# A change to a kernel

A Trainium2 kernel in raw Bass. Each change is traced through the code before it is run; then its result is given, and at the end why.

## The inputs

From the reference program:

~~~python
kernel_name = 'mk_prb_d1_jaxref_r4_3783dc'
_drawn_inputs = setup_inputs
def setup_inputs(seed: int=0):
    np.random.seed(seed)
    _w = jnp.asarray
    def _L0_attn_setup():
        import jax, jax.numpy as jnp
        import numpy as np
        DIM = 256
        H = 16
        HD = DIM // H
        BS = 64
        SPARSITY = 0.95
        SCALE = HD ** (-0.5)
        key = jax.random.key(seed)
        k1, k2, k3 = jax.random.split(key, 3)
        B, N = (2, 512)
        x = jax.random.normal(k1, (B, N, DIM), jnp.float32)
        qkv_w = jax.random.normal(k2, (3 * DIM, DIM), jnp.float32) * DIM ** (-0.5)
        proj_w = jax.random.normal(k3, (DIM, DIM), jnp.float32) * DIM ** (-0.5)
        proj_b = jnp.zeros((DIM,), jnp.float32)
        return {'x': x, 'qkv_w': qkv_w, 'proj_w': proj_w, 'proj_b': proj_b}
    _L0_attn_in = _L0_attn_setup()
    def _L0_ffn_setup():
        import jax, jax.numpy as jnp
        import numpy as np
        B, S, D = (2, 512, 256)
        E, K, F = (16, 2, 128)
        FS = 256
        key = jax.random.key(seed)
        ks = jax.random.split(key, 8)
        def w(k, shape, fan_in):
            return jax.random.normal(k, shape, jnp.float32) / np.sqrt(fan_in).astype(np.float32)
        return {'x': jax.random.normal(ks[0], (B, S, D), jnp.float32), 'Wr': w(ks[1], (D, E), D), 'Wg': w(ks[2], (E, D, F), D), 'Wu': w(ks[3], (E, D, F), D), 'Wd': w(ks[4], (E, F, D), F), 'Sg': w(ks[5], (D, FS), D), 'Su': w(ks[6], (D, FS), D), 'Sd': w(ks[7], (FS, D), FS)}
    _L0_ffn_in = _L0_ffn_setup()
    _d = {'L0_attn_x': _L0_attn_in['x'], 'L0_attn_qkv_w': _L0_attn_in['qkv_w'], 'L0_attn_proj_w': _L0_attn_in['proj_w'], 'L0_attn_proj_b': _L0_attn_in['proj_b'], 'L0_ffn_Wr': _L0_ffn_in['Wr'], 'L0_ffn_Wg': _L0_ffn_in['Wg'], 'L0_ffn_Wu': _L0_ffn_in['Wu'], 'L0_ffn_Wd': _L0_ffn_in['Wd'], 'L0_ffn_Sg': _L0_ffn_in['Sg'], 'L0_ffn_Su': _L0_ffn_in['Su'], 'L0_ffn_Sd': _L0_ffn_in['Sd']}
    _x0 = _d['L0_attn_x']
    _d['L0_attn_x'] = jax.random.normal(jax.random.fold_in(jax.random.key(seed), 1), (16, 512, 256), dtype=_x0.dtype)
    del _x0
    return _d
def setup_inputs(seed=0):
    import zlib
    import numpy as np
    out = dict(_drawn_inputs(seed))
    spreads = {'L0_attn_proj_b': (0.0, 0.1)}
    factors = {}
    for name, (base, spread) in spreads.items():
        noise = np.random.default_rng([zlib.crc32(name.encode()), seed]).standard_normal(out[name].shape)
        drawn = base * np.exp(spread * noise) if base else spread * noise
        out[name] = jnp.asarray(drawn.astype(out[name].dtype))
    for name, factor in factors.items():
        out[name] = (out[name] * factor).astype(out[name].dtype)
    return out
~~~

## The kernel

This version passes the check below. Parts that the changes do not touch are left out, as marked.

~~~python
from contextlib import ExitStack
import concourse.bass as bass
from concourse import mybir
ALU = mybir.AluOpType
ACT = mybir.ActivationFunctionType
AX = mybir.AxisListType.X
F32 = mybir.dt.float32
F32R = mybir.dt.float32r
I32 = mybir.dt.int32
P = 128
MASKED = -float(2 ** 100)
LN_EPS = 1e-5
class Order:
    def __init__(self, engine, sem, base=0):
        self.engine, self.sem, self.base, self.n = engine, sem, base, 0
# ... lines 16 to 20 left out
def f32(ap):
    return ap.bitcast(F32)
class Shapes:
    def __init__(self, x, qkv_wT, Wr, Wg, Sg):
        self.B, self.N, self.D = x.shape
        self.T = self.B * self.N
        self.KD = self.D // P
        self.TB = self.N // P
# ... lines 29 to 31 left out
        self.H, self.HD = 16, self.D // 16
        self.BS = 64
        self.M = self.N // self.BS
# ... lines 35 to 38 left out
def phase_route(nc, sh, dram, keep):
    B, N, D, KD, TB, NT, E = sh.B, sh.N, sh.D, sh.KD, sh.TB, sh.NT, sh.E
    ST, M = sh.SLOT_TILES, sh.M
    with ExitStack() as ctx:
        def sb(name, shape, dt=F32):
            return ctx.enter_context(nc.sbuf_tensor(name, shape, dt))
        def ps(name, shape=(P, 512)):
            return ctx.enter_context(nc.psum_tensor(name, list(shape), F32))
        def sem(name):
            return ctx.enter_context(nc.semaphore(name))
# ... lines 49 to 75 left out
        before = sb("before", [P, P])
# ... lines 77 to 109 left out
        def _(sp):
# ... lines 111 to 115 left out
            def step(b, i, load):
                ready, at, nxt = sp.snap(b + 1), sp.snap(b), sp.snap(b + 2)
# ... lines 118 to 129 left out
        def route_pairs(order):
# ... lines 131 to 152 left out
            v.tensor_tensor(r["pairs"][:].rearrange("p (e t) -> p t e", e=E), r["hot0"][:], r["hot1"][:],
                            ALU.add).then_inc(pairs_ready, 1)
# ... lines 155 to 169 left out
            do(v.scalar_tensor_tensor(out=r["base"][:], in0=r["begin"][:], scalar=float(P), in1=ahead[:, :, 0],
                                      op0=ALU.mult, op1=ALU.subtract))
# ... lines 172 to 181 left out
                do(v.tensor_reduce(r["slot"][:, j, :], r["cand"][:], AX, ALU.add))
            do(v.tensor_copy(keep["slot"][:], r["slot"][:]))
# ... lines 184 to 193 left out
            Q, G, W = ST // 2, sh.GATE_LAG, sh.DOWN_LAG
# ... lines 195 to 203 left out
        def _(pool):
# ... lines 205 to 220 left out
            nc.gpsimd.affine_select(out=keep["ident"][:], in_=keep["ident"][:], compare_op=ALU.not_equal, fill=1.0,
                                    base=0, pattern=[[-1, P]], channel_multiplier=1).then_inc(ident_made, 1)
            nc.gpsimd.affine_select(out=before[:], in_=before[:], compare_op=ALU.is_gt, fill=0.0,
                                    base=0, pattern=[[1, P]], channel_multiplier=-1).then_inc(ident_made, 1)
# ... lines 225 to 335 left out
                nc.tensor.matmul(ps_before[c][:], before[:], route["pairs"][:, cols], start=True, stop=True)
                last = nc.tensor.matmul(ps_all[c][:], ones[:], route["pairs"][:, cols], start=True, stop=True)
# ... lines 338 to 365 left out
def past(b, n):
    return not isinstance(b, int) or b >= n
# ... lines 368 to 381 left out
def phase_shared(nc, sh, dram, keep):
    B, N, D, KD, TB, NT, FS = sh.B, sh.N, sh.D, sh.KD, sh.TB, sh.NT, sh.FS
    M, BS, H, HD = sh.M, sh.BS, sh.H, sh.HD
    HG = P // HD
    KF = FS // P
    with ExitStack() as ctx:
        def sb(name, shape, dt=F32):
            return ctx.enter_context(nc.sbuf_tensor(name, shape, dt))
        def sem(name):
            return ctx.enter_context(nc.semaphore(name))
        def two(name, shape, dt=F32):
            return [sb(f"{name}{i}", shape, dt) for i in range(2)]
# ... lines 394 to 405 left out
        hh = [two(f"sh_hh{f}_", [P, N], F32R) for f in range(KF)]
        hl = [two(f"sh_hl{f}_", [P, N], F32R) for f in range(KF)]
        ps_gu = [[ctx.enter_context(nc.psum_tensor(f"sh_ps_gu{f}{g}", [P, N], F32)) for g in range(2)]
# ... lines 409 to 430 stand in the diff
        x_here = [sem(f"sh_x_here{i}") for i in range(2)]
# ... lines 432 to 449 left out
        def _(sp):
            for g, w in enumerate((dram["Sg"], dram["Su"])):
                sp.dma_start(w_in[:, :, g, :], w.rearrange("(k p) f -> p k f", p=P)).then_inc(w_here, 16)
            sp.dma_start(wd_in[:], dram["Sd"].rearrange("(k p) d -> p k d", p=P)).then_inc(w_here, 16)
            sp.dma_start(bias[:], dram["proj_b"].broadcast_to([P, D])).then_inc(w_here, 16)
            sp.dma_start(qkv_in[:], dram["qkv_wT"].rearrange("(k p) d -> p k d", p=P)[:, :, 0:2 * D]).then_inc(qkv_here, 16)
            for i in range(2):
                sp.dma_start(x_in[i][:], one(x_tok[i:i + 1])).then_inc(x_here[i], 16)
            def store_x(b, i):
                ready, at = (b + 1, b) if isinstance(b, int) else (sp.snap(b + 1), sp.snap(b))
                sp.wait_ge(xh_ready, ready)
                sp.wait_ge(xl_ready, ready)
# ... lines 462 to 472 stand in the diff
                sp.dma_start(one(part_tok[bass.ds(at, 1)]), part[i][:]).then_inc(part_stored[i], 16)
            def load(b, i):
                used, at = (b - 1, b) if isinstance(b, int) else (sp.snap(b - 1), sp.snap(b))
                sp.wait_ge(xb_ready, used)
                sp.dma_start(x_in[i][:], one(x_tok[bass.ds(at, 1)])).then_inc(x_here[i], 16)
# ... lines 478 to 482 left out
            with sp.Fori(2, B // 2) as h:
                for i in range(2):
# ... lines 485 to 512 stand in the diff
            def step(h, i):
                if past(h, 2):
                    pool.wait_ge(in_table[i], (h // 2 if isinstance(h, int) else h_half[0]) * (2 * G * 16))
                nc.gpsimd.tensor_copy(stage_place[i][:], keep["place"][:, :, bass.ds(h * G, G)]).then_inc(staged, 1)
                nc.gpsimd.tensor_copy(stage_token[i][:], keep["token"][:, bass.ds(h * G, G)]).then_inc(staged, 1)
# ... lines 518 to 532 left out
            for i in range(2):
                pool.wait_ge(in_table[i], (S // 2) * 2 * G * 16)
        @block.scalar
        def _(act):
            act.wait_ge(w_here, 64)
            nc.scalar.copy(w_part[0][:], w_in[:])
            nc.scalar.copy(wd_part[0][:], wd_in[:]).then_inc(w_high, 1)
            def high_x(b, i, before):
                if past(b, 2):
# ... lines 542 to 554 stand in the diff
                    act.wait_ge(gs_ready, KF * b - KF + f + 1)
                nc.scalar.activation(th[f][:], ps_gu[f][0][:], ACT.Tanh, scale=0.5).then_inc(tanh_ready, 1)
            def high_h(b, i, f):
# ... lines 558 to 560 left out
                nc.scalar.copy(hh[f][i][:], hid[f][:]).then_inc(hh_ready, 1)
            def step(b, hb, i):
                if not isinstance(b, int) or b < B - 1:
                    high_x(b + 1, 1 - i, hb + i)
                for f in range(KF):
# ... lines 566 to 573 stand in the diff
            with act.Fori(2, B // 2 - 1) as h:
                for i in range(2):
# ... lines 576 to 596 stand in the diff
                order = Order(dve, select_order)
                dve.wait_ge(c_in_psum, 1)
                order.done(nc.vector.tensor_reduce(c_top[:], ps_c[:], AX, ALU.max))
                order.wait()
                order.done(nc.vector.tensor_tensor(kept[:], ps_c[:], c_top[:].unsqueeze(2).broadcast_to([P, B, M]), ALU.is_ge))
# ... lines 602 to 608 stand in the diff
                    dve.wait_ge(gu_in_psum, KF * b - KF)
                    dve.wait_ge(x_stored[i], 32 * before)
                nc.vector.tensor_tensor(xl[i][:], keep["xT"][:, :, bass.ds(b * N, N)], f32(xh[i][:]),
                                        ALU.subtract).then_inc(xl_ready, 1)
            def hidden(b, f):
                dve.wait_ge(tanh_ready, KF * b + f + 1)
                nc.vector.scalar_tensor_tensor(out=gs[f][:], in0=th[f][:], scalar=1.0, in1=ps_gu[f][0][:],
                                               op0=ALU.add, op1=ALU.mult).then_inc(gs_ready, 1)
# ... lines 617 to 620 left out
                nc.vector.scalar_tensor_tensor(out=hid[f][:], in0=gs[f][:], scalar=0.5, in1=ps_gu[f][1][:],
                                               op0=ALU.mult, op1=ALU.mult).then_inc(hid_ready, 1)
# ... lines 623 to 625 left out
            def add_bias(b, hb, i):
                dve.wait_ge(x_here[i], 16 * hb + 16)
                nc.vector.tensor_tensor(xb[i][:], x_in[i][:], bias[:].unsqueeze(1).broadcast_to([P, TB, D]),
                                        ALU.add).then_inc(xb_ready, 1)
            def take_out(b, hb, i):
                if past(b, 2):
                    dve.wait_ge(part_stored[i], 16 * hb)
# ... lines 633 to 661 left out
        def _(pe):
# ... lines 663 to 669 left out
            def block_scores():
                pe.wait_ge(sums_ready, 1)
# ... lines 672 to 678 stand in the diff
            def gate_up(b, i):
# ... lines 680 to 708 left out
def phase_experts(nc, sh, dram, keep):
    D, KD, E, F, ST = sh.D, sh.KD, sh.E, sh.F, sh.SLOT_TILES
# ... lines 711 to 713 left out
    with ExitStack() as ctx:
        def sb(name, shape, dt=F32):
            return ctx.enter_context(nc.sbuf_tensor(f"ex_{name}", shape, dt))
        def ps(name, shape):
            return ctx.enter_context(nc.psum_tensor(f"ex_{name}", shape, F32))
        def sem(name):
            return ctx.enter_context(nc.semaphore(f"ex_{name}"))
# ... lines 721 to 757 left out
        def _(sp):
# ... lines 759 to 770 left out
            def step(p, i):
                i = i % 2
                at = p * (2 * P) if isinstance(p, int) else sp.snap(p * (2 * P))
                ready = p + 1 if isinstance(p, int) else sp.snap(p + 1)
# ... lines 775 to 795 left out
        def _(act):
# ... lines 797 to 824 left out
            half = [None]
# ... lines 826 to 874 left out
        def _(pe):
# ... lines 876 to 914 left out
            group = [None]
# ... lines 916 to 939 left out
def phase_attention(nc, sh, dram, keep):
    B, N, D, KD, TB, H, HD, M = sh.B, sh.N, sh.D, sh.KD, sh.TB, sh.H, sh.HD, sh.M
    G = 4
    Q = H // G
# ... lines 944 to 950 stand in the diff
    U = B * J
    WORK = ((1, "qk", 0), (2, "top", 0), (3, "qk", 1), (5, "o", 0), (7, "turn", 0), (9, "turn", 1), (10, "top", 1),
            (11, "qk", 2), (13, "o", 1), (15, "qk", 3), (17, "final", 0), (18, "top", 2), (19, "final", 1), (21, "o", 2),
            (23, "v", 0), (25, "v", 1), (26, "top", 3), (29, "o", 3))
    with ExitStack() as ctx:
        def sb(name, shape, dt=F32):
            return ctx.enter_context(nc.sbuf_tensor(f"at_{name}", shape, dt))
        def ps(name, shape):
            return ctx.enter_context(nc.psum_tensor(f"at_{name}", shape, F32))
        def sem(name):
            return ctx.enter_context(nc.semaphore(f"at_{name}"))
        ring = [ps(f"ring{i}", [P, 2, N]) for i in range(RING)]
        ps_pv = ps("ps_pv", [P, N])
        ps_work = ps("ps_work", [P, N])
        stack = [[sb(f"stack{s}{r}", [P, 4, N], F32R) for r in range(3)] for s in range(2)]
        pt = [sb(f"pt{t}", [P, G, N]) for t in range(TB)]
        w_part, wp_part = keep["qkv_part"], keep["proj_part"]
        vx = [sb(f"vx{i}", [P, TB, H, 2 * HD]) for i in range(3)]
        xh, xl = sb("xh", [P, KD, N], F32R), sb("xl", [P, KD, N], F32R)
# ... lines 970 to 976 stand in the diff
        on_raw = [sb(f"on_raw{c}", [P, N]) for c in range(KD)]
        on_part = [sb(f"on_part{x}", [P, KD, N], F32R) for x in range(2)]
        part = sb("part", [P, TB, D])
# ... lines 980 to 986 stand in the diff
            sem("qk_in_psum"), sem("raw_ready"), sem("split_high"), sem("split_ready"))
        qk_out = [sem(f"qk_out{g}") for g in range(KD)]
        stack_here = [sem(f"stack_here{g}") for g in range(KD)]
        s_in_psum, s_max = sem("s_in_psum"), sem("s_max")
        top_in_psum, top_high, top_low = sem("top_in_psum"), sem("top_high"), sem("top_low")
        top_here = [sem(f"top_here{i}") for i in range(2)]
# ... lines 993 to 996 left out
        on_in_psum, turn_ready, on_high, on_low = sem("on_in_psum"), sem("turn_ready"), sem("on_high"), sem("on_low")
# ... lines 998 to 1003 stand in the diff
        one = lambda ap: ap.rearrange("o p t d -> (o p) t d")
# ... lines 1005 to 1017 left out
        def at(j, first, last):
# ... lines 1019 to 1023 left out
        def group(c, q):
            return (2 * c + q // 2) % 3
        @block.sync
        def _(sp):
            def val(x):
                return x if isinstance(x, int) else sp.snap(x)
            def load_x(b):
                here, used = val(b), val(2 * b)
                if past(b, 1):
                    sp.wait_ge(v_in_psum, used)
# ... lines 1034 to 1081 stand in the diff
                sp.dma_start(one(out_tok[bass.ds(here, 1)]), part[:]).then_inc(out_stored, 16)
            def load_part(b):
                here, stored = val(b), val(16 * b)
                if past(b, 1):
# ... lines 1086 to 1126 stand in the diff
        @block.gpsimd
# ... lines 1128 to 1133 stand in the diff
            for i in range(3):
                nc.gpsimd.memset(vx[i][:], 0.0).then_inc(ones_made, 1)
            pool.wait_ge(ones_made, 4)
# ... lines 1137 to 1149 stand in the diff
                                        ALU.subtract).then_inc(split_ready, 1)
            def split_on(b, c):
# ... lines 1152 to 1157 stand in the diff
                                        ALU.subtract).then_inc(on_low, 1)
            def gather_y(b):
                if past(b, 1):
                    pool.wait_ge(added, 4 * b)
                nc.gpsimd.tensor_copy(stage[:], keep["slot"][:, :, bass.ds(TB * b, TB)]).then_inc(staged, 1)
                pool.wait_ge(staged, 1)
                pool.sem_clear(staged)
                for j in range(2):
                    for t in range(TB):
                        nc.gpsimd.indirect_dma_start(
                            out=yg[j][:, t, :], out_offset=None, in_=dram["y"],
                            in_offset=bass.IndirectOffsetOnAxis(ap=stage[:, j, t:t + 1], axis=0)).then_inc(y_here, 16)
            def add_y(b):
                pool.wait_ge(y_here, 2 * TB * 16 * (b + 1))
                for j in range(2):
                    nc.gpsimd.tensor_tensor(
                        yg[j][:], yg[j][:],
                        keep["weight"][:, j, bass.ds(TB * b, TB)].unsqueeze(2).broadcast_to([P, TB, D]),
                        ALU.mult).then_inc(added, 1)
                pool.wait_ge(part_here, 16 * b + 16)
# ... lines 1178 to 1187 stand in the diff
                    split_on(b - 1, 0)
                    split_on(b - 1, 1)
# ... lines 1190 to 1199 left out
        def _(act):
            def raw_qk(b, which):
                act.wait_ge(qk_in_psum, QK * b + which + 1)
                if past(b, 1) or which >= 2:
                    act.wait_ge(split_ready, QK * b + which - 1)
                nc.scalar.copy(qk_raw[which % 2][:], ps_work[:]).then_inc(raw_ready, 1)
            def take_v(b, c, o):
                act.wait_ge(v_in_psum, 2 * b + o + 1)
                nc.scalar.copy(vx[c][:, 2 * o:2 * o + 2, :, 0:HD],
                               ps_work[:].rearrange("p (t h d) -> p t h d", t=2, h=H)).then_inc(v_ready, 1)
            def raw_on(b, c):
# ... lines 1211 to 1213 left out
                nc.scalar.copy(on_raw[c][:], ps_work[:]).then_inc(turn_ready, 1)
            def take_pv(u):
# ... lines 1216 to 1218 left out
                nc.scalar.copy(o_unit[:], ps_pv[:]).then_inc(pv_ready, 1)
            def exp_pair(b, c, j):
                n, t, pair = J * b + j, j % HALF // 2, j % 2
                act.wait_ge(st_in_psum, n + 1)
                if pair == 0 and past(n, HALF):
# ... lines 1224 to 1230 stand in the diff
                take_v(0, 0, o)
            def body(b, c, first=False, last=False):
# ... lines 1233 to 1249 left out
        def _(dve):
            v = nc.vector
            def max_pair(b, slot, m, u, k):
# ... lines 1253 to 1257 left out
                v.tensor_reduce(cols[:, :, TB * pair + t], slot[0][:], AX, ALU.max).then_inc(s_max, 1)
            def take_top(u, q, past_use):
                i = q % 2
# ... lines 1261 to 1269 stand in the diff
                dve.wait_ge(ot_in_psum, u + 1)
                o = ps_work[:].rearrange("p (t g c) -> p t g c", t=TB, g=G)
                if past(u, 1):
                    dve.wait_ge(on_ready, u)
                v.reciprocal(rec[:], o[:, :, :, HD]).then_inc(rec_ready, 1)
# ... lines 1275 to 1277 left out
                v.tensor_tensor(on[:, :, q * G * HD:(q + 1) * G * HD].rearrange("p t (g d) -> p t g d", g=G),
                                o[:, :, :, 0:HD], rec[:].unsqueeze(3).broadcast_to([P, TB, G, HD]),
                                ALU.mult).then_inc(on_ready, 1)
            def add_final(b, o):
                dve.wait_ge(added, 4 * (b + 1))
                dve.wait_ge(fin_in_psum, 2 * b + o + 1)
                rows = part[:, 2 * o:2 * o + 2, :].rearrange("p t d -> p (t d)")
                v.tensor_tensor(rows, ps_work[:], rows, ALU.add).then_inc(fin_ready, 1)
# ... lines 1286 to 1289 left out
            def body(b, c, first=False, last=False):
                for j in range(J):
                    q = j // HALF
                    if not (last and q >= 2):
                        max_pair(b, (s_slot(c, j), q % 2), J * b + j + 2 * HALF, Q * b + q + 2, j % HALF)
# ... lines 1295 to 1301 stand in the diff
                            take_o(b - 1, Q - 1)
# ... lines 1303 to 1309 left out
        def _(pe):
            def qk(b, which):
# ... lines 1312 to 1340 left out
            def top_by_query(u, q):
                pe.wait_ge(s_max, HALF * u + HALF)
                nc.tensor.transpose(ps_work[0:G * TB, 0:P], top[q % 2][:], keep["ident"][:]).then_inc(top_in_psum, 1)
# ... lines 1344 to 1348 left out
            def work_free(b, name, which):
                if name == "qk":
                    pe.wait_ge(raw_ready, QK * (b + 1) + which + 1)
                elif name == "v":
                    pe.wait_ge(v_ready, 2 * (b + 1) + which + 1)
                elif name == "top":
                    pe.wait_ge(top_low, Q * b + which + 2)
                elif name == "o":
                    pe.wait_ge(on_ready, Q * b + which)
# ... lines 1358 to 1360 left out
                    pe.wait_ge(fin_ready, 2 * b + (which - 1))
# ... lines 1362 to 1368 stand in the diff
                    last = nc.tensor.matmul(slot[:, half, :], stack[0][r][rows, pl, t * P:(t + 1) * P],
                                            stack[1][r][rows, pl, :], start=True, stop=True)
                last.then_inc(s_in_psum, 1)
# ... lines 1372 to 1378 stand in the diff
                    last = nc.tensor.matmul(slot[:, half, :], stack[1][r][rows, pl, t * P:(t + 1) * P],
                                            stack[0][r][rows, pl, :], start=True, stop=True)
                last.then_inc(st_in_psum, 1)
            def pv(b, c, q, t):
# ... lines 1383 to 1389 left out
                for g in range(G):
# ... lines 1391 to 1397 stand in the diff
                qk(0, which)
            for o in range(2):
                pe.wait_ge(*((v_ready, 1) if o else (raw_ready, QK)))
# ... lines 1401 to 1408 left out
            def body(b, c, first=False, last=False):
                for j in range(J):
# ... lines 1411 to 1414 left out
                    else:
                        pe.wait_ge(s_max, n + 2 * HALF - 1)
# ... lines 1417 to 1427 left out
                    for name, which in at(j, first, last):
                        earlier = [w for k, *w in WORK if present(*w, first, last)]
                        here = earlier.index([name, which])
# ... lines 1431 to 1450 left out
            pe.wait_ge(on_ready, Q * B - 1)
            o_by_token(Q * B - 1)
            for c in range(KD):
                pe.wait_ge(*((turn_ready, KD * (B - 1) + 1) if c else (on_ready, Q * B)))
# ... lines 1455 to 1458 left out
def build(nc, x, qkv_wT, proj_wT, proj_b, Wr, Wg, Wu, Wd, Sg, Su, Sd, out, phases=9):
    sh = Shapes(x, qkv_wT, Wr, Wg, Sg)
    dram = dict(x=x, qkv_wT=qkv_wT, proj_wT=proj_wT, proj_b=proj_b, Wr=Wr, Wg=Wg, Wu=Wu, Wd=Wd, Sg=Sg, Su=Su,
                Sd=Sd, out=out)
    def scratch(name, shape, dt=F32):
        dram[name] = nc.dram_tensor(f"scratch_{name}", list(shape), dt, kind="Internal").ap()
# ... lines 1465 to 1476 stand in the diff
        keep = dict(
            ident=sb("ident", [P, P]),
            slot=sb("slot", [P, 2, sh.NT], I32),
# ... lines 1480 to 1485 stand in the diff
            keep["xT"] = inner.enter_context(nc.sbuf_tensor("xT_all", [P, sh.KD, sh.T], F32))
            keep["xsum"] = inner.enter_context(nc.sbuf_tensor("xsum", [P, sh.KD, sh.B * sh.M], F32))
            phase_route(nc, sh, dram, keep)
# ... lines 1489 to 1496 left out
def kernel(L0_attn_x, L0_attn_qkv_w, L0_attn_proj_w, L0_attn_proj_b, L0_ffn_Wr, L0_ffn_Wg, L0_ffn_Wu, L0_ffn_Wd,
           L0_ffn_Sg, L0_ffn_Su, L0_ffn_Sd):
# ... lines 1499 to 1505 stand in the diff
    nc = bacc.Bacc("TRN2", target_bir_lowering=False, num_devices=1)
    args = [nc.dram_tensor(n, a.shape, mybir.dt.from_np(a.dtype), kind="ExternalInput").ap()
# ... lines 1508 to 1511 left out
~~~

## The check

Each version is built for the chip and then run in the instruction-level simulator with its race detector on. The run must end, and the outputs must be finite and agree with the reference within bounds. A version can fail by a data race, a semaphore race, a deadlock, NaN or inf, wrong values, a read of memory that it has not written, or a refusal by the build. The simulator fills memory that was never written with NaN and refuses most reads of bytes that still belong to an earlier tile.

## Change 1, to the kernel above

~~~diff
--- before.py
+++ after.py
@@ -409,22 +409,20 @@
                  for f in range(KF)]
         ps_out = [ctx.enter_context(nc.psum_tensor(f"sh_ps_out{i}", [P, 2, D], F32)) for i in range(TB // 2)]
         qkv_in = sb("sh_qkv_in", [P, KD, 2 * D])
-        own_head = sb("sh_own_head", [P, HG])
+        own_all = sb("sh_own_all", [P, 2, 4, HD])
+        own_head = sb("sh_own_head", [P, 2, 4])
         eye_all = sb("sh_eye_all", [P, H, M])
         eye = sb("sh_eye", [P, M])
         k_sum = sb("sh_k_sum", [P, KD, B, M])
-        q_own = [sb(f"sh_q_own{g}", [P, B, HG, M]) for g in range(KD)]
+        q_own = [sb(f"sh_q_own{g}", [P, B, 2, M, 4]) for g in range(KD)]
         c_top = sb("sh_c_top", [P, B])
         kept = sb("sh_kept", [P, B, M])
         kept2 = sb("sh_kept2", [P, B, M])
-        mask = sb("sh_mask", [P, B, M])
-        wide = two("sh_wide", [P, M, BS])
         ps_sum = ctx.enter_context(nc.psum_tensor("sh_ps_sum", [P, 2, KD, B * M], F32))
         ps_c = ctx.enter_context(nc.psum_tensor("sh_ps_c", [P, B, M], F32))
         qkv_here, select_made, sums_in_psum = sem("sh_qkv_here"), sem("sh_select_made"), sem("sh_sums_in_psum")
+        own_made = sem("sh_own_made")
         sums_ready, c_in_psum, select_order = sem("sh_sums_ready"), sem("sh_c_in_psum"), sem("sh_select_order")
-        mask_ready, wide_ready = sem("sh_mask_ready"), sem("sh_wide_ready")
-        wide_stored = [sem(f"sh_wide_stored{i}") for i in range(2)]
         w_here = sem("sh_w_here")
         w_high = sem("sh_w_high")
         w_low = sem("sh_w_low")
@@ -462,11 +460,6 @@
                 for x, parts in enumerate((xh, xl)):
                     sp.dma_start(dram["xp"][bass.ds(at, 1), x].rearrange("o p k n -> (o p) k n"),
                                  f32(parts[i][:])).then_inc(x_stored[i], 16)
-            def store_wide(b, i):
-                ready, at = (b + 1, b) if isinstance(b, int) else (sp.snap(b + 1), sp.snap(b))
-                sp.wait_ge(wide_ready, ready)
-                sp.dma_start(dram["mask"][bass.ds(at, 1)].rearrange("o p n -> (o p) n"),
-                             wide[i][:].rearrange("p m c -> p (m c)")).then_inc(wide_stored[i], 16)
             def step(b, i):
                 ready, at = ((TB // 2) * (b + 1), b) if isinstance(b, int) else (sp.snap((b + 1) * (TB // 2)), sp.snap(b))
                 sp.wait_ge(part_ready, ready)
@@ -485,28 +478,22 @@
                     load(2 * h + i, i)
                     store_x(2 * h + i - 1, 1 - i)
                     step(2 * h + i - 2, i)
-                    store_wide(2 * h + i - 4, i)
             store_x(B - 1, 1)
             for b in range(B - 2, B):
                 step(b, b % 2)
-            for b in range(B - 4, B):
-                store_wide(b, b % 2)
             for i in range(2):
                 sp.wait_ge(part_stored[i], 16 * (B // 2))
                 sp.wait_ge(x_stored[i], 32 * (B // 2))
-                sp.wait_ge(wide_stored[i], 16 * (B // 2))
         @block.gpsimd
         def _(pool):
-            nc.gpsimd.memset(own_head[:], 1.0).then_inc(select_made, 1)
+            nc.gpsimd.memset(own_all[:], 1.0).then_inc(select_made, 1)
             nc.gpsimd.memset(eye_all[:], 1.0).then_inc(select_made, 1)
             pool.wait_ge(select_made, 2)
-            nc.gpsimd.affine_select(out=eye_all[:], in_=eye_all[:], compare_op=ALU.is_equal, fill=0.0, base=0,
-                                    pattern=[[-M, H], [-1, M]], channel_multiplier=1).then_inc(select_made, 1)
-            nc.gpsimd.affine_select(out=own_head[:], in_=own_head[:], compare_op=ALU.is_ge, fill=0.0, base=0,
-                                    pattern=[[-HD, HG]], channel_multiplier=1).then_inc(select_made, 1)
-            pool.wait_ge(select_made, 4)
-            nc.gpsimd.affine_select(out=own_head[:], in_=own_head[:], compare_op=ALU.is_gt, fill=0.0, base=HD,
-                                    pattern=[[HD, HG]], channel_multiplier=-1).then_inc(select_made, 1)
+            by_row = eye_all[:].rearrange("p (a r) m -> p a r m", r=4)
+            nc.gpsimd.affine_select(out=by_row, in_=by_row, compare_op=ALU.is_equal, fill=0.0, base=0,
+                                    pattern=[[-4 * M, H // 4], [-1, 4], [-4, M]], channel_multiplier=1).then_inc(select_made, 1)
+            nc.gpsimd.affine_select(out=own_all[:], in_=own_all[:], compare_op=ALU.is_equal, fill=0.0, base=0,
+                                    pattern=[[-4 * HD, 2], [-1, 4], [-4, HD]], channel_multiplier=1).then_inc(select_made, 1)
             G = 4
             stage_place = [sb(f"sh_stage_place{i}", [P, 2, G], I32) for i in range(2)]
             stage_token = [sb(f"sh_stage_token{i}", [P, G], I32) for i in range(2)]
@@ -542,13 +529,6 @@
                     act.wait_ge(gu_in_psum, KF * b - KF)
                     act.wait_ge(x_stored[i], 32 * before)
                 nc.scalar.copy(xh[i][:], keep["xT"][:, :, bass.ds(b * N, N)]).then_inc(xh_ready, 1)
-            def widen(b, hb, i):
-                if past(b, 2):
-                    act.wait_ge(wide_stored[i], 16 * hb)
-                else:
-                    act.wait_ge(mask_ready, 1)
-                nc.scalar.copy(wide[i][:], mask[:, bass.ds(b, 1), :].rearrange("p o m -> p (o m)").unsqueeze(2)
-                               .broadcast_to([P, M, BS])).then_inc(wide_ready, 1)
             def tanh(b, f):
                 act.wait_ge(gu_in_psum, KF * b + f + 1)
                 if past(b, 1):
@@ -566,8 +546,6 @@
                     tanh(b, f)
                 for f in range(KF):
                     high_h(b, i, f)
-                if past(b, 2):
-                    widen(b - 2, hb - 1, i)
             high_x(0, 0, 0)
             for b in range(4):
                 step(b, b // 2, b % 2)
@@ -576,21 +554,22 @@
                     step(2 * h + i, h, i)
             for b in range(B - 2, B):
                 step(b, b // 2, b % 2)
-            for b in range(B - 2, B):
-                widen(b, b // 2, b % 2)
         @block.vector
         def _(dve):
             dve.wait_ge(w_high, 1)
             nc.vector.tensor_tensor(w_part[1][:], w_in[:], f32(w_part[0][:]), ALU.subtract)
             nc.vector.tensor_tensor(wd_part[1][:], wd_in[:], f32(wd_part[0][:]), ALU.subtract).then_inc(w_low, 1)
             def block_means():
-                dve.wait_ge(select_made, 5)
+                dve.wait_ge(select_made, 4)
                 dve.wait_ge(sums_in_psum, 1)
                 nc.vector.tensor_copy(k_sum[:].rearrange("p k b m -> p k (b m)"), ps_sum[:, 1])
+                nc.vector.tensor_reduce(own_head[:], own_all[:], AX, ALU.max).then_inc(own_made, 1)
+                dve.wait_ge(own_made, 1)
                 for g in range(KD):
-                    last = nc.vector.tensor_tensor(
-                        q_own[g][:], ps_sum[:, 0, g].rearrange("p (b m) -> p b m", m=M).unsqueeze(2).broadcast_to([P, B, HG, M]),
-                        own_head[:].unsqueeze(1).unsqueeze(3).broadcast_to([P, B, HG, M]), ALU.mult)
+                    for e in range(2):
+                        last = nc.vector.tensor_tensor(
+                            q_own[g][:, :, e], ps_sum[:, 0, g].rearrange("p (b m) -> p b m", m=M).unsqueeze(3).broadcast_to([P, B, M, 4]),
+                            own_head[:, e].unsqueeze(1).unsqueeze(2).broadcast_to([P, B, M, 4]), ALU.mult)
                 last.then_inc(sums_ready, 1)
                 nc.vector.tensor_reduce(eye[:], eye_all[:].rearrange("p h m -> p m h"), AX, ALU.max)
             def select():
@@ -602,7 +581,7 @@
                 order.wait()
                 order.done(nc.vector.tensor_tensor(kept2[:], kept[:], eye[:].unsqueeze(1).broadcast_to([P, B, M]), ALU.max))
                 order.wait()
-                nc.vector.tensor_scalar(mask[:], kept2[:], -1.0, -MASKED, ALU.add, ALU.mult).then_inc(mask_ready, 1)
+                nc.vector.tensor_scalar(keep["mask"][:], kept2[:], -1.0, -MASKED, ALU.add, ALU.mult)
             def low_x(b, i, before):
                 dve.wait_ge(xh_ready, b + 1)
                 if past(b, 2):
@@ -672,7 +651,7 @@
                 for b in range(B):
                     for g in range(KD):
                         last = nc.tensor.matmul(ps_c[HG * M * g:HG * M * (g + 1), b, :],
-                                                q_own[g][:, b].rearrange("p h m -> p (h m)"), k_sum[:, g, b, :],
+                                                q_own[g][:, b].rearrange("p e m r -> p (e m r)"), k_sum[:, g, b, :],
                                                 start=True, stop=True)
                 last.then_inc(c_in_psum, 1)
             pe.wait_ge(w_low, 1)
@@ -944,7 +923,7 @@
     HALF = 2 * TB
     J = Q * HALF
     QK = 2 * KD
-    PAIRED, MASK0 = 2 * HD, 3 * HD
+    MASK0 = 3 * HD
     TOP0 = MASK0 + M
     ROWS = TOP0 + 2
     RING = 3
@@ -970,7 +949,7 @@
         qk_raw = [sb(f"qk_raw{s}", [P, N]) for s in range(2)]
         qk_part = [[sb(f"qk_part{s}{x}", [P, N], F32R) for x in range(2)] for s in range(2)]
         top = [sb(f"top{i}", [P, G * TB]) for i in range(2)]
-        top_part = [[sb(f"top_part{i}{x}", [G * TB, P], F32R) for x in range(2)] for i in range(2)]
+        top_part = [sb(f"top_part{i}", [G * TB, 2, P], F32R) for i in range(2)]
         o_unit = sb("o_unit", [P, N])
         rec = sb("rec", [P, TB, G])
         on = sb("on", [P, TB, D])
@@ -980,7 +959,9 @@
         yg = [sb(f"yg{j}", [P, TB, D]) for j in range(2)]
         stage = sb("stage", [P, 2, TB], I32)
         block_of = sb("block_of", [M, N])
-        minus = sb("minus", [2, N])
+        minus = sb("minus", [M, N])
+        zero = sb("zero", [M, N])
+        wide = sb("wide", [P, M, sh.BS])
         consts, ones_made, const_rows = sem("consts"), sem("ones_made"), sem("const_rows")
         x_here = sem("x_here")
         qk_in_psum, raw_ready, split_high, split_ready = (
@@ -998,6 +979,8 @@
         fin_in_psum, fin_ready = sem("fin_in_psum"), sem("fin_ready")
         staged, y_here, added = sem("staged"), sem("y_here"), sem("added")
         part_here, out_stored = sem("part_here"), sem("out_stored")
+        begun, widened = sem("begun"), sem("widened")
+        mask_out = [sem(f"mask_out{g}") for g in range(KD)]
         tokens = lambda t: t.rearrange("(b t p) d -> b p t d", p=P, t=TB)
         part_tok = tokens(dram["part"])
         out_tok = dram["out"].rearrange("b (t p) d -> b p t d", p=P)
@@ -1034,48 +1017,43 @@
                 for x, into in enumerate((xh, xl)):
                     sp.dma_start(f32(into[:]), dram["xp"][bass.ds(here, 1), x].rearrange("o p k n -> (o p) k n")
                                  ).then_inc(x_here, 16)
-            def store_qk(b, which):
+            def slot(s, r, x):
+                return dram["stack"][s, r].rearrange("(e z) r n -> e (z r) n", e=2)[:, 4 * HD * x:4 * HD * (x + 1)]
+            def store_qk(b, c, which):
                 g, s = which // 2, which % 2
-                here, ready = val(b), val(QK * b + which + 1)
+                ready = val(QK * b + which + 1)
                 sp.wait_ge(split_ready, ready)
+                r = (2 * c + g) % 3
                 high, low = (f32(qk_part[s][x][:]) for x in range(2))
-                paired = lambda x: dram["qk"][bass.ds(here, 1), s, g, :, x, :].rearrange("o p n -> (o p) n")
-                sp.dma_start(paired(0), high).then_inc(qk_out[g], 16)
-                if s == 0:
-                    sp.dma_start(paired(1), low).then_inc(qk_out[g], 16)
-                else:
-                    sp.dma_start(paired(1), high).then_inc(qk_out[g], 16)
-                    sp.dma_start(dram["k_low"][bass.ds(here, 1), g].rearrange("o p n -> (o p) n"),
-                                 low).then_inc(qk_out[g], 16)
+                for x, rows in enumerate((high, high, low) if s else (high, low, high)):
+                    sp.dma_start(slot(s, r, x), rows).then_inc(qk_out[g], 16)
+            def store_mask(b, c):
+                ready = val(b + 1)
+                sp.wait_ge(widened, ready)
+                for g in range(KD):
+                    loaded = val(32 * b if g else 32 * b - 32)
+                    if past(b, 2 - g):
+                        sp.wait_ge(stack_here[1 - g], loaded)
+                    for e in range(2):
+                        rows = dram["stack"][1, (2 * c + g) % 3, 64 * e + MASK0:64 * e + TOP0].rearrange("m r n -> (m r) n")
+                        sp.dma_start(rows, wide[64 * g + 32 * e:64 * g + 32 * e + 32].rearrange("p m c -> p (m c)")
+                                     ).then_inc(mask_out[g], 16)
             def load_stack(b, c, g):
-                here, out = val(b), val(80 * b + 80)
+                out, masks = val(96 * b + 96), val(32 * b + 32)
                 if g == 1 and past(b, 1):
                     sp.wait_ge(st_in_psum, val(J * b - J // 2))
+                sp.wait_ge(mask_out[g], masks)
+                sp.wait_ge(qk_out[g], out)
                 r = (2 * c + g) % 3
-                for half in range(2):
-                    lo = 64 * half
-                    heads = dram["mask"][bass.ds(here, 1)].rearrange("o (r e m) n -> (o e) m r n", e=2, m=M)
-                    sp.dma_start(f32(stack[1][r][lo + MASK0:lo + TOP0, :, :]),
-                                 heads[half, :, 4 * g:4 * g + 4, :]).then_inc(stack_here[g], 16)
-                sp.wait_ge(qk_out[g], out)
-                for half in range(2):
-                    lo = 64 * half
-                    for s in range(2):
-                        both = dram["qk"][bass.ds(here, 1), s, g].rearrange("o (r e d) x n -> (o e) (d x) r n", e=2, d=HD)
-                        sp.dma_start(f32(stack[s][r][lo:lo + PAIRED, :, :]), both[half]).then_inc(stack_here[g], 16)
-                    third = dram["qk"][bass.ds(here, 1), 0, g, :, 0, :].rearrange("o (r e d) n -> (o e) d r n", e=2, d=HD)
-                    sp.dma_start(f32(stack[0][r][lo + PAIRED:lo + MASK0, :, :]), third[half]).then_inc(stack_here[g], 16)
-                    third = dram["k_low"][bass.ds(here, 1), g].rearrange("o (r e d) n -> (o e) d r n", e=2, d=HD)
-                    sp.dma_start(f32(stack[1][r][lo + PAIRED:lo + MASK0, :, :]), third[half]).then_inc(stack_here[g], 16)
+                for s in range(2):
+                    sp.dma_start(f32(stack[s][r][:]), dram["stack"][s, r]).then_inc(stack_here[g], 16)
             def top_rows(b, c, q):
                 ready = val(Q * b + q + 1)
                 sp.wait_ge(top_low, ready)
                 pairs = slice((q % 2) * 2, (q % 2) * 2 + 2)
-                for half in range(2):
-                    for x in range(2):
-                        row = 64 * half + TOP0 + x
-                        sp.dma_start(f32(stack[0][group(c, q)][row:row + 1, pairs, :]).rearrange("o r n -> o (r n)"),
-                                     f32(top_part[q % 2][x][half * HALF:(half + 1) * HALF, :])).then_inc(top_here[q % 2], 16)
+                for x in range(2):
+                    sp.dma_start(f32(stack[0][group(c, q)][TOP0 + x::64, pairs, :]).rearrange("e r n -> e (r n)"),
+                                 f32(top_part[q % 2][:, x, :])).then_inc(top_here[q % 2], 16)
             def store_out(b):
                 here, ready = val(b), val(2 * b + 2)
                 sp.wait_ge(fin_ready, ready)
@@ -1086,41 +1064,43 @@
                     sp.wait_ge(out_stored, stored)
                 sp.dma_start(part[:], one(part_tok[bass.ds(here, 1)])).then_inc(part_here, 16)
             load_x(0)
-            sp.wait_ge(consts, 4)
+            sp.wait_ge(consts, 5)
             for r in range(3):
-                for half in range(2):
-                    lo = 64 * half
-                    sp.dma_start(f32(stack[0][r][lo + MASK0:lo + TOP0, :, :]),
-                                 block_of[:].unsqueeze(1).broadcast_to([M, 4, N])).then_inc(const_rows, 16)
-                    sp.dma_start(f32(stack[1][r][lo + TOP0:lo + ROWS, :, :]),
-                                 minus[:].unsqueeze(1).broadcast_to([2, 4, N])).then_inc(const_rows, 16)
+                for e in range(2):
+                    for s, row, what in ((0, MASK0, block_of), (0, TOP0, zero), (1, TOP0, minus)):
+                        sp.dma_start(dram["stack"][s, r, 64 * e + row:64 * e + row + M],
+                                     what[:].unsqueeze(1).broadcast_to([M, 4, N])).then_inc(const_rows, 16)
+            store_mask(0, 0)
+            sp.wait_ge(const_rows, 16 * 18)
             for which in range(QK):
-                store_qk(0, which)
+                store_qk(0, 0, which)
                 if which % 2:
                     load_stack(0, 0, which // 2)
             load_part(0)
             top_rows(0, 0, 0)
             load_x(1)
             def body(b, c, first=False, last=False):
+                d = (c + 1) % 3
                 top_rows(b, c, 1)
                 if not last:
-                    store_qk(b + 1, 0)
-                    store_qk(b + 1, 1)
-                    load_stack(b + 1, (c + 1) % 3, 0)
+                    store_mask(b + 1, d)
+                    store_qk(b + 1, d, 0)
+                    store_qk(b + 1, d, 1)
+                    load_stack(b + 1, d, 0)
                 top_rows(b, c, 2)
                 if not last:
-                    store_qk(b + 1, 2)
-                    store_qk(b + 1, 3)
+                    store_qk(b + 1, d, 2)
+                    store_qk(b + 1, d, 3)
                 top_rows(b, c, 3)
                 if not last:
-                    load_stack(b + 1, (c + 1) % 3, 1)
+                    load_stack(b + 1, d, 1)
                 if not first:
                     store_out(b - 1)
                     load_part(b)
                 if not isinstance(b, int) or b + 2 < B:
                     load_x(b + 2)
                 if not last:
-                    top_rows(b + 1, (c + 1) % 3, 0)
+                    top_rows(b + 1, d, 0)
             batches(sp, body)
             store_out(B - 1)
             sp.wait_ge(out_stored, 16 * B)
@@ -1128,6 +1108,7 @@
         def _(pool):
             nc.gpsimd.memset(block_of[:], 1.0).then_inc(ones_made, 1)
             nc.gpsimd.memset(minus[:], -1.0).then_inc(consts, 1)
+            nc.gpsimd.memset(zero[:], 0.0).then_inc(consts, 1)
             pool.wait_ge(ones_made, 1)
             nc.gpsimd.affine_select(out=block_of[:], in_=block_of[:], compare_op=ALU.is_equal, fill=0.0, base=0,
                                     pattern=[[1, M], [0, sh.BS]], channel_multiplier=-1).then_inc(consts, 1)
@@ -1137,13 +1118,21 @@
             for i in range(3):
                 last = nc.gpsimd.memset(vx[i][:, :, :, HD:HD + 1], 1.0)
             last.then_inc(consts, 2)
+            def widen(b):
+                if past(b, 1):
+                    for g in range(KD):
+                        pool.wait_ge(mask_out[g], 32 * b)
+                    pool.sem_inc(begun, 1)
+                nc.gpsimd.tensor_copy(wide[:], keep["mask"][:, bass.ds(b, 1), :].rearrange("p o m -> p (o m)").unsqueeze(2)
+                                      .broadcast_to([P, M, sh.BS])).then_inc(widened, 1)
             def split(b, which):
                 s = which % 2
                 pool.wait_ge(raw_ready, QK * b + which + 1)
                 if which >= 2:
-                    pool.wait_ge(qk_out[0], 80 * b + 80)
+                    pool.wait_ge(qk_out[0], 96 * b + 96)
                 elif past(b, 1):
-                    pool.wait_ge(qk_out[1], 80 * b)
+                    pool.wait_ge(qk_out[1], 96 * b)
+                pool.sem_inc(begun, 1)
                 nc.gpsimd.tensor_copy(qk_part[s][0][:], qk_raw[s][:]).then_inc(split_high, 1)
                 pool.wait_ge(split_high, QK * b + which + 1)
                 nc.gpsimd.tensor_tensor(qk_part[s][1][:], qk_raw[s][:], f32(qk_part[s][0][:]),
@@ -1152,6 +1141,7 @@
                 pool.wait_ge(turn_ready, KD * b + c + 1)
                 if past(b, 1):
                     pool.wait_ge(fin_in_psum, 2 * b)
+                pool.sem_inc(begun, 1)
                 nc.gpsimd.tensor_copy(on_part[0][:, c, :], on_raw[c][:]).then_inc(on_high, 1)
                 pool.wait_ge(on_high, KD * b + c + 1)
                 nc.gpsimd.tensor_tensor(on_part[1][:, c, :], on_raw[c][:], f32(on_part[0][:, c, :]),
@@ -1178,10 +1168,12 @@
                 for j in range(2):
                     pool.wait_ge(added, 4 * b + 2 + j)
                     nc.gpsimd.tensor_tensor(part[:], part[:], yg[j][:], ALU.add).then_inc(added, 1)
+            widen(0)
             for which in range(QK):
                 split(0, which)
             def body(b, c, first=False, last=False):
                 if not last:
+                    widen(b + 1)
                     split(b + 1, 0)
                     split(b + 1, 1)
                 if not first:
@@ -1224,7 +1216,7 @@
                     act.wait_ge(pv_in_psum, (J // 2) * b + j // 2 - TB + 1)
                 nc.scalar.activation(pt[t][:, 2 * pair:2 * pair + 2, :], st_slot(c, j)[:], ACT.Exp,
                                      scale=float(HD) ** -0.5).then_inc(exp_ready, 1)
-            act.wait_ge(consts, 4)
+            act.wait_ge(consts, 5)
             for which in range(QK):
                 raw_qk(0, which)
             for o in range(2):
@@ -1261,9 +1253,9 @@
                 dve.wait_ge(top_in_psum, u + 1)
                 if past_use is not None:
                     dve.wait_ge(top_here[i], past_use)
-                v.tensor_copy(top_part[i][0][:], ps_work[0:G * TB, 0:P]).then_inc(top_high, 1)
+                v.tensor_copy(top_part[i][:, 0, :], ps_work[0:G * TB, 0:P]).then_inc(top_high, 1)
                 dve.wait_ge(top_high, u + 1)
-                v.tensor_tensor(top_part[i][1][:], ps_work[0:G * TB, 0:P], f32(top_part[i][0][:]),
+                v.tensor_tensor(top_part[i][:, 1, :], ps_work[0:G * TB, 0:P], f32(top_part[i][:, 0, :]),
                                 ALU.subtract).then_inc(top_low, 1)
             def take_o(b, q):
                 u = Q * b + q
@@ -1295,7 +1287,7 @@
                     for name, which in at(j, first, last):
                         if name == "top":
                             uses = 2 * b + (which + 1) // 2
-                            take_top(Q * b + which + 1, (which + 1) % Q, 64 * uses if past(b, 1) or which >= 1 else None)
+                            take_top(Q * b + which + 1, (which + 1) % Q, 32 * uses if past(b, 1) or which >= 1 else None)
                         elif name == "o" and which:
                             take_o(b, which - 1)
                         elif name == "o":
@@ -1362,7 +1354,7 @@
             def s_pair(slot, b, c, q, k):
                 t, pair = k // 2, k % 2
                 if k == 0 and q % 2 == 0:
-                    pe.wait_ge(stack_here[q // 2], 160 * b + 160)
+                    pe.wait_ge(stack_here[q // 2], 32 * b + 32)
                 r, pl = group(c, q), (q % 2) * 2 + pair
                 for half in range(2):
                     rows = slice(64 * half, 64 * half + TOP0)
@@ -1372,7 +1364,7 @@
             def st_pair(slot, b, c, j):
                 q, t, pair = j // HALF, j % HALF // 2, j % 2
                 if j % HALF == 0:
-                    pe.wait_ge(top_here[q % 2], 128 * b + 64 * (q // 2) + 64)
+                    pe.wait_ge(top_here[q % 2], 64 * b + 32 * (q // 2) + 32)
                 r, pl = group(c, q), (q % 2) * 2 + pair
                 for half in range(2):
                     rows = slice(64 * half, 64 * half + ROWS)
@@ -1391,7 +1383,6 @@
                     last = nc.tensor.matmul(ps_pv[2 * HD * g:2 * HD * (g + 1), :], vx[c][:, t, G * q + g, :],
                                             pt[t][:, g, :], start=(t == 0), stop=(t == TB - 1))
                 last.then_inc(pv_in_psum, 1)
-            pe.wait_ge(const_rows, 16 * 12)
             for which in range(QK):
                 if which:
                     pe.wait_ge(raw_ready, which)
@@ -1465,12 +1456,10 @@
     slots = sh.SLOT_TILES * P
     scratch("xn", [sh.T, sh.D])
     scratch("xp", [sh.B, 2, P, sh.KD, sh.N])
-    scratch("mask", [sh.B, P, sh.N])
     scratch("part", [sh.T, sh.D])
     scratch("table", [slots, 1], I32)
     scratch("y", [slots, sh.D])
-    scratch("qk", [sh.B, 2, sh.KD, P, 2, sh.N])
-    scratch("k_low", [sh.B, sh.KD, P, sh.N])
+    scratch("stack", [2, 3, P, 4, sh.N])
     with ExitStack() as ctx:
         def sb(name, shape, dt=F32):
             return ctx.enter_context(nc.sbuf_tensor(name, shape, dt))
@@ -1480,6 +1469,7 @@
             place=sb("place", [P, 2, sh.NT], I32),
             token=sb("token", [P, sh.NT], I32),
             weight=sb("weight", [P, 2, sh.NT]),
+            mask=sb("mask", [P, sh.B, sh.M]),
             experts=sb("experts", [1, sh.SLOT_TILES // 2 + sh.DOWN_LAG], I32),
         )
         with ExitStack() as inner:
@@ -1499,7 +1489,11 @@
     import numpy as np
     import concourse.bacc as bacc
     from concourse.bass_utils import run_bass_kernel_spmd
-    arrays = dict(x=L0_attn_x, qkv_wT=np.asarray(L0_attn_qkv_w).T, proj_wT=np.asarray(L0_attn_proj_w).T,
+    def by_half(w):
+        three, half, d = w.shape[0] // 3, 2, w.shape[1]
+        rows = w[:2 * three].reshape(-1, 4, half, 16, d).transpose(0, 2, 3, 1, 4).reshape(2 * three, d)
+        return np.concatenate([rows, w[2 * three:]])
+    arrays = dict(x=L0_attn_x, qkv_wT=by_half(np.asarray(L0_attn_qkv_w)).T, proj_wT=np.asarray(L0_attn_proj_w).T,
                   proj_b=np.asarray(L0_attn_proj_b).reshape(1, -1), Wr=L0_ffn_Wr, Wg=L0_ffn_Wg, Wu=L0_ffn_Wu,
                   Wd=L0_ffn_Wd, Sg=L0_ffn_Sg, Su=L0_ffn_Su, Sd=L0_ffn_Sd)
     arrays = {f"in_{n}": np.ascontiguousarray(a) for n, a in arrays.items()}
~~~

### Trace

1. Hunks in order.
- Shared phase buffers: `own_all` [P,2,4,16] added, `own_head` [P,2,4], `q_own` [P,B,2,M,4]; `mask`, `wide`, `mask_ready`, `wide_ready`, `wide_stored` gone; `own_made` new.
- Shared sp: `store_wide` and its waits gone. Shared pool: new affine patterns, `select_made` ends at 4. Shared act: `widen` gone. DVE: own-head reduce, q_own product per e, mask into `keep["mask"]`. PE: `(e m r)` columns.
- Attention: `top_part` merged, `minus` [8,N], `zero`, `wide`, semaphores `begun`, `widened`, `mask_out`.
- sp: `stack` DRAM image [2,3,P,4,N], new `store_qk`, `store_mask`, `load_stack`, `top_rows`, constants. Pool: `widen`, thresholds 96. DVE/PE: thresholds 32 and 64, `const_rows` wait gone.
- build: scratch list, `keep["mask"]`; host: `by_half`.

2. Host order. `w[:512].reshape(4,4,2,16,256)` is (group, r, half, z, d); transposed to (group, e, z, r). Row within 128 is 64e+4z+r, and the original head is 8g+2r+e, which is the head that the old `(r e d)` view read. V rows follow unchanged. Q and K get the same order, so contractions agree.

3. Selection masks. `own_all` is 1 where p-64e-r-4z = 0, which matches that row order; reducing z gives [P,2,4]. `eye_all` is 1 where p = 32a+r+4m, a=0..3. Column order of `(e m r)` is 32e+4m+r, and PSUM rows start at 64g, so row = 64g+32e+4m+r = 32a+4m+r with a=2g+e. Consistent. The product operands have three free dims each: [B,M,4] against a stride-0 last dim and a broadcast `own_head[:, e]`; one PSUM input only.

4. Are the same-engine DVE reads covered? The Trainium skill's VectorE page says DRAIN does not make a read-after-write safe. `own_head` is closed by `dve.wait_ge(own_made, 1)`. Pool gives two memset increments and two select increments, and DVE waits 4. The two selects touch separate tensors, after `wait_ge(select_made, 2)`. Both selects work in place per partition.

5. `keep["mask"]` is written with no increment. Its readers are in the attention phase, two phases on; DVE issues many later incremented instructions (`add_bias`, `hidden`, `xl`) whose results sp and PE wait for before that phase ends. The block boundary code is not printed, but `eye` and other values rely on the same FIFO. `kept2` is ordered by `order.wait()`. Removed act work took only `mask_ready`/`wide_stored` waits, used by nothing else printed.

6. DRAM image coverage. Each half has z rows 0..63. `slot` merges (z r) and takes 64x..64x+63, i.e. z=16x..16x+15, x=0..2, so rows 0..47. Source partition 64e+4z+r lands at e, 4z+r. Q stores high, low, high and K stores high, high, low: the three products qh·kh, ql·kh, qh·kl. Rows 48..55: `block_of` for s=0, `store_mask` for s=1. Rows 56..63: `zero` or `minus`, eight rows each. Full loads therefore read only written bytes. Element counts of [2,64,512] and [128,512] agree; differing shapes also occur in the old [1,1024] from [8,128] transfer.

7. Mask rows. `wide[64g+32e : +32]` is m-major with r inner, and the destination `(m r) n` is the same. 32×512 on each side.

8. Constants. consts: minus 1, zero 1, block_of 1, last 2 = 5; sp and act wait 5. const_rows: 3×2×3 = 18 DMAs, and sp waits 288 before any load. Does PE need its removed wait? Its first reads wait `stack_here`, whose loads follow sp's wait, so it is covered.

9. DRAM slot reuse. Slot is (2b+g)%3, last used three groups before. For (b,0) that is (b-1)'s predecessor's (b-2,1): `stack_here[1]` ≥ 32b-32, exactly b-1 loads of 32. For (b,1) it is (b-1,0): `stack_here[0]` ≥ 32b. b=1: g=0 is slot 2, fresh; g=1 is slot 0, waits 32. b=2: g=0 is slot 1, waits 32 for load (0,1); g=1 is slot 2, waits 64. `store_qk` follows `store_mask` on sp.

10. Can the first of those waits be met by a mixture? The DMA page warns that two in-flight DMAs sharing a semaphore can. At `store_mask(b)`, load (b-1,1) is already issued. But that load waited `st_in_psum` ≥ J(b-1)-16, and the sp had also passed `top_rows(b-2,·,3)`, which needs scores for q=3 and so PE's `stack_here[1]` ≥ 32(b-2)+32. The earlier load was complete. `stack_here[0]` has no later load issued yet.

11. SBUF reuse now includes rows 56 and up. Load (b+1,0) overwrites (b-1,1): preceding `top_rows(b,c,1)` waits `top_low` Qb+2, whose transpose is at j=2 of body b, behind all of batch b-1's transposed scores in PE order. Those also waited for the top-row DMAs. Load (b+1,1) overwrites (b,0) and waits `st_in_psum` ≥ J(b+1)-16, the last use by q=0,1. New top rows come only after scores, hence after the load. Score reads stop at row 56, so `top_rows` does not meet them.

12. `top_rows`: `TOP0+x::64` gives rows 56/120 or 57/121. Source [16,128], partition 8·half+k, goes to [2,1024]; order agrees. Partitions step in dim 0, which DMA takes. Two DMAs give 32 per use, 64 per parity per batch: st waits 64b+32(q//2)+32, reuse waits 32·uses. Batch 0, q=2: 64. Agrees.

13. qk_out: six DMAs = 96 per group and batch; split waits 96b+96 or 96b, load 96b+96. mask_out: two DMAs = 32; `widen(b)` waits 32b for both groups, so `wide` is free. load waits 32b+32, with the next mask store not yet issued. `begun` has no waiter.

14. Cycle? Body b: pool `widen(b+1)` needs mask store b, issued in body b-1; sp then needs widened b+2, followed by split. sp's waits on `stack_here` need only DMAs already issued. At the last batch, `not last` skips both sides. No cycle.

15. Space: printed attention buffers sum to about 168,200 B, persistent ones add roughly 20 KB, under about 208 KiB. The shared phase shrinks.

16. Forecast: no fault found. The riskiest access is the rewrite of a DRAM slot while a load might read it; `sp.wait_ge(stack_here[1 - g], loaded)` closes it. Remaining doubt is builder acceptance of the stepped-partition DMA and of `sem_inc`.

Verdict before the run: it passes the check (chance of passing: 84 in 100).

### Result

The version passed the check. It also gave the right result on a Trainium2 chip.

## Why change 1 passed

A near version failed with a semaphore race:

~~~text
SemaphoreRace: SP (I-3240) waits for semaphore $220 at_mask_out >= 32, which can be met by SP (I-3226) (incremented it to 16), SP (I-3227) (incremented it to 32) and also by SP (I-3228) (incremented it to 48), SP (I-3229) (incremented it to 64): on hardware the wait may pass after either.
~~~

From that version to this one:

~~~diff
--- before.py
+++ after.py
@@ -980,5 +980,6 @@
         staged, y_here, added = sem("staged"), sem("y_here"), sem("added")
         part_here, out_stored = sem("part_here"), sem("out_stored")
-        begun, widened, mask_out = sem("begun"), sem("widened"), sem("mask_out")
+        begun, widened = sem("begun"), sem("widened")
+        mask_out = [sem(f"mask_out{g}") for g in range(KD)]
         tokens = lambda t: t.rearrange("(b t p) d -> b p t d", p=P, t=TB)
         part_tok = tokens(dram["part"])
@@ -1037,10 +1038,10 @@
                         rows = dram["stack"][1, (2 * c + g) % 3, 64 * e + MASK0:64 * e + TOP0].rearrange("m r n -> (m r) n")
                         sp.dma_start(rows, wide[64 * g + 32 * e:64 * g + 32 * e + 32].rearrange("p m c -> p (m c)")
-                                     ).then_inc(mask_out, 16)
+                                     ).then_inc(mask_out[g], 16)
             def load_stack(b, c, g):
-                out, masks = val(96 * b + 96), val(64 * b + 32 * g + 32)
+                out, masks = val(96 * b + 96), val(32 * b + 32)
                 if g == 1 and past(b, 1):
                     sp.wait_ge(st_in_psum, val(J * b - J // 2))
-                sp.wait_ge(mask_out, masks)
+                sp.wait_ge(mask_out[g], masks)
                 sp.wait_ge(qk_out[g], out)
                 r = (2 * c + g) % 3
@@ -1120,5 +1121,6 @@
             def widen(b):
                 if past(b, 1):
-                    pool.wait_ge(mask_out, 64 * b)
+                    for g in range(KD):
+                        pool.wait_ge(mask_out[g], 32 * b)
                     pool.sem_inc(begun, 1)
                 nc.gpsimd.tensor_copy(wide[:], keep["mask"][:, bass.ds(b, 1), :].rearrange("p o m -> p (o m)").unsqueeze(2)
~~~

The easiest place to break was the hand-over from `store_mask` to `load_stack`. `store_mask(b, c)` issues four DMAs in one go, two for each `g`. `load_stack(b, c, 0)` needs only the two of `g` = 0, while those of `g` = 1 may still be in flight.

The near version counted all four on one `mask_out` and waited for `64 * b + 32 * g + 32`. That is 32 for batch 0, group 0, likely the wait in the message. The message shows four increments, to 16, 32, 48 and 64, any of which may supply the 32. The rule comes from the message and from the Trainium skill's DMA page: in-flight DMAs that share a semaphore can fill each other's count. The load could then read mask rows of the `stack` image before they landed.

The line that keeps this right is `mask_out = [sem(f"mask_out{g}") for g in range(KD)]`, used with `.then_inc(mask_out[g], 16)` and the wait for `32 * b + 32`. That value is the whole total issued for the group so far, because the next `store_mask` comes after both loads on sp. In `widen`, the old `64 * b` was also a full total; the new loop waits `32 * b` on each group before `wide` is rewritten.

The trace in hindsight. The forecast was right. Step 13 decided it: two DMAs make 32 per group, and the load waits `32b+32`, "with the next mask store not yet issued". Step 10 asked the same mixture question of `stack_here` and closed it through `top_rows` and the score waits. 

Step 5 rested partly on the unprinted phase boundary. Step 11 took the PE order from a body that is mostly left out, and step 15 estimated persistent space from lines not all printed. The result settles the two open doubts, the builder's acceptance of the stepped-partition DMA and of `sem_inc`, and shows that the space sufficed. The chip gave the right result in its own run.

To carry over. When a change issues several DMAs together and later waits for only some of them, check that each wait asks for the full total issued so far on its semaphore, or that the DMAs it is meant for are known to be complete before the later ones are issued, as step 10 shows for `stack_here[1]`; otherwise a partial threshold on a shared semaphore can be met by the others.
